# A change to a kernel

A Trainium2 kernel in raw Bass. Each change is traced through the code before it is run; then its result is given, and at the end why.

## The inputs

From the reference program:

~~~python
kernel_name = 'mk_metaformer_d1_conv_nchw384_r2_16ce35'
~~~

The reference program's inputs, by name, type and shape:

~~~text
x: float32 [16, 192, 32, 32]
L0_conv_temperature: float32 [8, 1, 1]
L0_conv_qkv_w: float32 [576, 192]
L0_conv_qkv_b: float32 [576]
L0_conv_proj_w: float32 [192, 192]
L0_conv_proj_b: float32 [192]
L0_ffn_gate_w: float32 [192, 4]
L0_ffn_gate_b: float32 [4]
L0_ffn_w1: float32 [4, 192, 768]
L0_ffn_b1: float32 [4, 768]
L0_ffn_w2: float32 [4, 768, 192]
L0_ffn_b2: float32 [4, 192]
~~~

## The kernel

This version passes the check below. Parts that the changes do not touch are left out, as marked.

~~~python
from contextlib import ExitStack
import concourse.bass as bass
from concourse import mybir
F32 = mybir.dt.float32
F16 = mybir.dt.float16
I32 = mybir.dt.int32
ALU = mybir.AluOpType
ACT = mybir.ActivationFunctionType
AX = mybir.AxisListType
B, C, NTOK = 16, 192, 1024
NH, HD = 8, 24
P = 128
HC = C // 2
NT = NTOK // P
HALF = 512
QKV = 3 * C
QCOLS = QKV // 2
NE, HID = 4, 4 * C
# ... lines 19 to 25 stand in the diff
QRING = 2
LN1_EPS, LN2_EPS, NORM_EPS = 1e-6, 1e-5, 1e-12
MAGIC = 1597463007.0
PRODUCTS = [(0, 0, P), (1, 1, P), (2, 2, P), (0, 3, P), (1, 4, 64)]
class Steps:
    def __init__(self, eng, sem, base=0):
        self.eng, self.sem, self.base, self.n = eng, sem, base, 0
    def mark(self, ins):
        ins.then_inc(self.sem, 1)
        self.n += 1
        return self.n
    def wait(self, n):
        self.eng.wait_ge(self.sem, self.base + n)
    def now(self, ins):
        self.wait(self.mark(ins))
def rsqrt(eng, steps, v, y, t):
    steps.now(eng.tensor_scalar(t.bitcast(I32), v.bitcast(I32), 1, None, ALU.logical_shift_right))
    steps.now(eng.tensor_scalar(y.bitcast(I32), t.bitcast(I32), -1.0, MAGIC, ALU.mult, ALU.add))
    for _ in range(3):
# ... lines 45 to 51 stand in the diff
    steps.mark(eng.tensor_scalar(mean, mean, 0.5, 0.0, ALU.mult, ALU.add))
# ... lines 53 to 112 stand in the diff
    def sem(name):
        return ctx.enter_context(nc.semaphore(name))
    x_img = x.rearrange("b (k c) h w -> b c k (h w)", k=2)
    x1_img = x1_tokens.rearrange("(b t p) c -> b p t c", p=P, t=NT)
    ident = sb("ident", [P, P])
    ident16 = sb("ident16", [P, P], F16)
    w_qkv = sb("w_qkv", [P, 5, QKV], F16)
    w_proj = sb("w_proj", [HC, 2, C])
    bias_qkv = sb("bias_qkv", [P, QKV])
    bias_proj = sb("bias_proj", [P, C])
    temps = sb("temps", [P, NH])
    shift = sb("shift", [P, 2, NH])
    x_in = sb("x_in", [HC, 2, NTOK])
    x_tok = sb("x_tok", [P, NT, C])
    x_res = sb("x_res", [P, 2, NT, C])
    stats = sb("stats", [P, NT, 6])
    mean = sb("mean", [P, NT])
    var = sb("var", [P, NT])
    rstd = sb("rstd", [P, NT])
    tmp8 = sb("tmp8", [P, NT])
    xn = sb("xn", [P, C])
    xn_split = sb("xn_split", [P, 2, 2 * C], F16)
    xn_t = sb("xn_t", [P, 2, 3, P], F16)
    qk = sb("qk", [P, NT, 2 * NH, HD])
    qk_sq = sb("qk_sq", [P, 2 * NH, HD])
# ... lines 138 to 144 stand in the diff
    probs = sb("probs", [P, PRING, NTOK])
    o_sb = sb("o_sb", [P, 2, 2, NTOK])
    o_norm = sb("o_norm", [P, 2, C])
    o_rec = sb("o_rec", [P, NH])
    o_t = sb("o_t", [HC, 2, 2, P])
    x1 = sb("x1", [P, NT, C])
    flat = probs[:, :, :].rearrange("p r n -> p (r n)")
    w_src = flat[0:HC, 0:6 * 2 * C].rearrange("p (j c) -> p j c", j=6)
    p_src = flat[0:HC, 2304:2304 + 2 * C].rearrange("p (j c) -> p j c", j=2)
    w_f32 = flat[:, 3072:3072 + 3 * QKV].rearrange("p (s n) -> p s n", s=3)
    ps_s = ctx.enter_context(nc.psum_tensor("ps_s", [P, 2, 2, HALF], F32))
    ps_o = ctx.enter_context(nc.psum_tensor("ps_o", [P, 2, HALF], F32))
    ps_m = ctx.enter_context(nc.psum_tensor("ps_m", [P, 2, HALF], F32))
    s_const = sem("s_const")
    s_zero = sem("s_zero")
    s_x1_free = sem("s_x1_free")
# ... lines 161 to 165 left out
    with nc.Block() as block:
        @block.sync
        def _(sp):
            wv = qkv_w.rearrange("(j r) c -> r j c", r=HC)
            sp.dma_start(w_src[:, :, 0:C], wv).then_inc(s_wload, 16)
            sp.dma_start(w_src[:, :, C:2 * C], wv).then_inc(s_wload, 16)
            sp.dma_start(p_src, proj_w.rearrange("(j r) c -> r j c", r=HC)).then_inc(s_wload, 16)
            sp.dma_start(bias_qkv[:, :], qkv_b.rearrange("(a n) -> a n", a=1).to_broadcast([P, QKV])).then_inc(s_bload, 16)
            sp.dma_start(bias_proj[:, :], proj_b.rearrange("(a n) -> a n", a=1).to_broadcast([P, C])).then_inc(s_bload, 16)
            sp.dma_start(temps[:, :], temp.rearrange("h a b -> (a b) h").to_broadcast([P, NH])).then_inc(s_bload, 16)
        @block.gpsimd
        def _(pool):
            pool.memset(ident[:, :], 0.0).then_inc(s_zero, 1)
            pool.memset(ident16[:, :], 0.0).then_inc(s_zero, 1)
            pool.wait_ge(s_zero, 2)
            for m in (ident, ident16):
                pool.affine_select(out=m[:, :], in_=m[:, :], compare_op=ALU.not_equal, fill=1.0, base=0,
                                   pattern=[[-1, P]], channel_multiplier=1).then_inc(s_const, 1)
# ... lines 184 to 191 stand in the diff
            pe.wait_ge(s_const, 1)
            pe.wait_ge(s_wload, 48)
            n = 0
            for s, lo in ((0, 0), (1, P), (2, 64)):
                for j in range(6):
                    if n >= 2:
                        pe.wait_ge(s_wt_free, n - 1)
                    pe.transpose(ps_m[:, n % 2, 0:HC], w_src[:, j, lo:lo + P], ident[0:HC, 0:HC]).then_inc(s_wt, 1)
                    n += 1
            for k in range(2):
                for j in range(2):
                    pe.wait_ge(s_wt_free, n - 1)
                    pe.transpose(ps_m[0:HC, n % 2, 0:HC], p_src[:, j, k * HC:(k + 1) * HC],
                                 ident[0:HC, 0:HC]).then_inc(s_wt, 1)
                    n += 1
        @block.vector
        def _(dve):
            st = Steps(dve, s_setup)
            n = 0
            for s in range(3):
                for j in range(6):
                    dve.wait_ge(s_wt, n + 1)
                    dve.tensor_scalar(w_f32[:, s, j * HC:(j + 1) * HC], ps_m[:, n % 2, 0:HC], WSCALE, None,
                                      ALU.mult).then_inc(s_wt_free, 1)
                    n += 1
            for k in range(2):
                for j in range(2):
                    dve.wait_ge(s_wt, n + 1)
                    dve.tensor_copy(w_proj[:, k, j * HC:(j + 1) * HC],
                                    ps_m[0:HC, n % 2, 0:HC]).then_inc(s_wt_free, 1)
                    n += 1
            dve.wait_ge(s_wt_free, n)
            st.now(dve.tensor_copy(w_qkv[:, 0:3, :], w_f32))
            st.now(dve.tensor_tensor(w_qkv[:, 3, :], w_f32[:, 0, :], w_qkv[:, 0, :], ALU.subtract))
# ... lines 226 to 243 stand in the diff
    s_probs = sem("s_probs")
# ... lines 245 to 268 stand in the diff
            mm = pe.matmul(ps_s[:, u % 2, f, :], stacks[:, par, 1, h, m * P:(m + 1) * P],
                           stacks[:, par, 0, h, f * HALF:(f + 1) * HALF], start=True, stop=True)
        mm.then_inc(s_scores, 1)
    def pv(pe, img, par, k):
        p, f = k // 2, k % 2
        g, m = p // (UNITS // 4), p % (UNITS // 4) // 2
        if f == 0:
            pe.wait_ge(s_probs, UNITS * img + 2 * p + 2)
        if p % (UNITS // 4) == 0 and not (isinstance(img, int) and img == 0 and g == 0):
            pe.wait_ge(s_o, 4 * img + 2 * g + f - 1)
        for u in (2 * p, 2 * p + 1):
            j = u % GH
            mm = pe.matmul(ps_o[32 * j:32 * j + 32, f, :], v_aug[:, par, m, g * GH + j, :],
                           probs[:, u % PRING, f * HALF:(f + 1) * HALF], start=(m == 0), stop=(m == NT - 1))
        mm.then_inc(s_pv, 1)
    def products(pe, out, slot, cols):
# ... lines 285 to 295 stand in the diff
            if t == 0:
                pe.wait_ge(s_x, 16 * (img + 2))
            for k in range(2):
                mm = pe.transpose(bank[:, k * HC:(k + 1) * HC], x_in[:, k, tile], ident[0:HC, 0:HC])
        elif kind == "n":
            pe.wait_ge(s_xn, npre + t + 1)
            b16 = bank.bitcast(F16)
            for k in range(3):
# ... lines 304 to 310 stand in the diff
            if kind == "q":
                pe.wait_ge(s_qk, npre + t + 1)
            b16 = bank.bitcast(F16)
            for h in range(NH):
                mm = pe.transpose(b16[0:4 * HD, h * P:(h + 1) * P],
                                  qk_split[:, t % QRING, NH * "qk".index(kind) + h, :, :].rearrange("p a d -> p (a d)"),
                                  ident16[:, :])
        elif kind == "a":
            if t == 0:
                pe.wait_ge(s_o, 4 * img)
# ... lines 321 to 336 stand in the diff
            if u >= 3 and attend:
                pv(pe, img, par, u - 3)
# ... lines 339 to 371 stand in the diff
        elif kind == "v":
            dve.scalar_tensor_tensor(v_aug[:, nxt, t, :, 0:HD], bank[:, HC:HC + C].rearrange("p (h d) -> p h d", d=HD),
                                     1.0 / WSCALE, bias_qkv[:, 2 * C:QKV].rearrange("p (h d) -> p h d", d=HD),
# ... lines 375 to 387 stand in the diff
            dve.tensor_tensor(o_norm[:, t % 2, :].rearrange("p (h d) -> p h d", d=HD), o[:, :, 0:HD],
                              o_rec[:, :].unsqueeze(2).to_broadcast([P, NH, HD]), ALU.mult).then_inc(s_job_done, 1)
        elif kind == "b":
            dve.tensor_copy(o_t[:, t % 2, :, :].rearrange("p k n -> p (k n)"),
                            bank[0:HC, 0:2 * P]).then_inc(s_job_done, 1)
        else:
# ... lines 394 to 440 stand in the diff
            dve.wait_ge(s_xn, NT * (img + 1))
            dve.wait_ge(s_qk, NT * (img + 1))
        for u in range(UNITS):
            if u in (1, 2) and has_post(img):
                take_o(dve, img - 1, 1 - par, 1, u - 1)
# ... lines 446 to 463 stand in the diff
            assert pre.n == PRE_STEPS, (pre.n, PRE_STEPS)
    with nc.Block() as block:
        @block.sync
        def _(sp):
            sp.dma_start(x_in[:, :, :], x_img[0]).then_inc(s_x, 16)
            sp_image(sp, -1)
            sp_image(sp, 0)
            with sp.Fori(0, B // 2 - 1) as i:
                for k in range(2):
                    sp_image(sp, i * 2 + 1 + k)
            sp_image(sp, B - 1)
            sp_image(sp, B)
            sp.wait_ge(s_x1_free, 16 * (B + 1))
        @block.tensor
        def _(pe):
            pe_image(pe, -1, 1, attend=False)
            pe_image(pe, 0, 0)
            with pe.Fori(0, B // 2 - 1) as i:
                for k in range(2):
                    pe_image(pe, i * 2 + 1 + k, 1 - k)
            pe_image(pe, B - 1, 1)
# ... lines 485 to 502 stand in the diff
            dve_image(dve, 0, 0)
            with dve.Fori(0, B // 2 - 1) as i:
                for k in range(2):
                    dve_image(dve, i * 2 + 1 + k, 1 - k)
            dve_image(dve, B - 1, 1)
            dve_image(dve, B, 0, attend=False)
BT = 4
BTOK = BT * P
NBLK = B * NTOK // BTOK
STEPS = NE * NK
LAG = 2
HBUF, HSPLIT = 3, 4
MLP_PRE_STEPS = 59
SPLIT_STEPS = 7
F_AT, N_AT, G_AT = 4, 10, 14
EXP_AT, GATE_AT = 16, 17
def mlp_jobs_at(blk, n):
    post = not isinstance(blk, int) or blk >= 1
    pre = not isinstance(blk, int) or blk + 1 < NBLK
    jobs = []
    if post and F_AT <= n < F_AT + BT:
        jobs.append(("f", n - F_AT))
    if pre and N_AT <= n < N_AT + BT:
        jobs.append(("n", n - N_AT))
    if pre and n == G_AT:
        jobs.append(("g", 0))
    return jobs
def mlp_job_base(blk):
    if isinstance(blk, int) and blk <= 0:
        return (BT + 1) * (blk + 1)
    if isinstance(blk, int) and blk == NBLK:
        return mlp_job_base(blk - 1) + BT
    return 2 * (BT + 1) + (2 * BT + 1) * (blk - 1)
def mlp_phase(nc, ctx, x1_tokens, gate_w, gate_b, w1, b1, w2, b2, out):
    def sb(name, shape, dt=F32):
        return ctx.enter_context(nc.sbuf_tensor(name, shape, dt))
    def sem(name):
        return ctx.enter_context(nc.semaphore(name))
# ... lines 541 to 543 left out
    ident16 = sb("m_ident16", [P, P], F16)
    w1_sb = sb("w1_sb", [P, NE, 5, HID], F16)
    w2_sb = sb("w2_sb", [P, NE, 2, NK, C], F16)
    wg_sb = sb("wg_sb", [P, 5, NE], F16)
# ... lines 548 to 556 left out
    stats = sb("m_stats", [P, BT, 6])
    mean = sb("m_mean", [P, BT])
    var = sb("m_var", [P, BT])
# ... lines 560 to 562 left out
    xn_split = sb("m_xn_split", [P, BT, 2 * C], F16)
    xn_t = sb("m_xn_t", [P, 2, 3, BTOK], F16)
    h_f32 = sb("h_f32", [P, HBUF, BTOK])
    h_split = sb("h_split", [P, HSPLIT, 2, BTOK], F16)
# ... lines 567 to 587 left out
    with nc.Block() as block:
        @block.sync
        def _(sp):
            for e in range(NE):
                if e >= 2:
                    sp.wait_ge(s_setup, SPLIT_STEPS * (e - 1))
                for s, (lo, hi, at) in enumerate(((0, P, 0), (P, C, 0), (64, C, 0))):
                    sp.dma_start(stage1[at:at + hi - lo, e % 2, s, :], w1[e, lo:hi, :]).then_inc(s_wl[e % 2], 16)
                sp.dma_start(stage1[64:P, e % 2, 1, :], w1[e, 0:64, :]).then_inc(s_wl[e % 2], 16)
                sp.dma_start(stage2[:, e % 2, :, :], w2[e].rearrange("(k p) c -> p k c", p=P)).then_inc(s_wl[e % 2], 16)
        @block.scalar
        def _(act):
# ... lines 600 to 603 left out
            act.dma_start(bias2[:, :, :], b2.rearrange("(a e) c -> a e c", a=1).to_broadcast([P, NE, C])).then_inc(s_bl, 16)
            act.dma_start(bias_g[:, :], gate_b.rearrange("(a e) -> a e", a=1).to_broadcast([P, NE])).then_inc(s_bl, 16)
        @block.gpsimd
        def _(pool):
# ... lines 608 to 611 left out
            for m in (ident, ident16):
                pool.affine_select(out=m[:, :], in_=m[:, :], compare_op=ALU.not_equal, fill=1.0, base=0,
                                   pattern=[[-1, P]], channel_multiplier=1).then_inc(s_const, 1)
            own = Steps(pool, s_const, 2)
            for i in range(1, NE):
                own.now(pool.memset(lower[:, i, 0:i], 1.0))
            pool.memset(y_out[:, 0, 0:1], 0.0).then_inc(s_out, 16)
        @block.tensor
        def _(pe):
# ... lines 621 to 624 left out
        def _(dve):
            st = Steps(dve, s_setup)
            def split(src, parts, lows):
                st.now(dve.tensor_scalar(src, src, WSCALE, None, ALU.mult))
                st.now(dve.tensor_copy(parts, src))
                for a, hi, lo in lows:
                    st.mark(dve.tensor_tensor(lo, a, hi, ALU.subtract))
                st.wait(st.n)
# ... lines 633 to 646 left out
    s_job = sem("m_job")
    s_job_done = sem("m_job_done")
# ... lines 649 to 659 left out
    def first(blk):
        return isinstance(blk, int) and blk == -1
    def sp_block(sp, blk, img, half):
        if not isinstance(blk, int) or blk >= 1:
            sp.wait_ge(s_job_done, mlp_job_base(blk) + BT)
            sp.dma_start(out_img[img][:, :, half * BTOK:(half + 1) * BTOK], y_out[:, :, :]).then_inc(s_out, 16)
        if not isinstance(blk, int) or blk + 2 < NBLK:
            nxt = blk + 2 if isinstance(blk, int) else (blk + 2) % NBLK
            sp.wait_ge(s_acc0, blk + 2)
            sp.dma_start(x1_in[:, :, :], x1_blk[nxt]).then_inc(s_x1, 16)
    def first_product(pe, blk, par, n):
        e, k = n // NK, n % NK
        if n == 0:
            pe.wait_ge(s_job_done, mlp_job_base(blk))
        if not (isinstance(blk, int) and STEPS * blk + n < HBUF):
            pe.wait_ge(s_gelu, STEPS * blk + n - HBUF + 1)
        for i, (c, w, rows) in enumerate(PRODUCTS):
            mm = pe.matmul(ps_h[:, n % HBUF, :], w1_sb[0:rows, e, w, k * P:(k + 1) * P], xn_t[0:rows, par, c, :],
                           start=(i == 0), stop=(i == 4))
        mm.then_inc(s_w1, 1)
    def second_product(pe, blk, n):
        e, k = n // NK, n % NK
        pe.wait_ge(s_h, STEPS * blk + n + 1)
        if k == 0 and not (isinstance(blk, int) and NE * blk + e < 2):
# ... lines 684 to 692 left out
    def pe_mlp_job(pe, blk, par, base, j, job):
        kind, t = job
        if not (first(blk) and j == 0):
            pe.wait_ge(s_job_done, base + j)
        if kind == "f":
# ... lines 698 to 701 left out
        elif kind == "n":
            if t == 0:
                pe.wait_ge(s_xn, blk + 2)
            b16 = ps_j[:, :].bitcast(F16)
            for k in range(3):
                mm = pe.transpose(b16[:, k * P:(k + 1) * P], xn_split[:, t, k * P:(k + 1) * P], ident16[:, :])
        else:
            for t in range(BT):
                for i, (c, w, rows) in enumerate(PRODUCTS):
                    mm = pe.matmul(ps_j[:, t * NE:(t + 1) * NE], xn_t[0:rows, 1 - par, c, t * P:(t + 1) * P],
                                   wg_sb[0:rows, w, :], start=(i == 0), stop=(i == 4))
        mm.then_inc(s_job, 1)
    def pe_block(pe, blk, par, main=True):
        base, j = mlp_job_base(blk), 0
        for n in range(STEPS):
# ... lines 717 to 720 left out
            elif n < LAG and (not isinstance(blk, int) or blk >= 1):
                second_product(pe, blk - 1, STEPS - LAG + n)
            for job in mlp_jobs_at(blk, n):
                pe_mlp_job(pe, blk, par, base, j, job)
                j += 1
    def act_block(act, blk, main=True):
        for n in range(STEPS):
            if main:
                act.wait_ge(s_w1, STEPS * blk + n + 1)
                if not (isinstance(blk, int) and STEPS * blk + n < HBUF):
                    act.wait_ge(s_h, STEPS * blk + n - HBUF + 1)
                act.activation(h_f32[:, n % HBUF, :], ps_h[:, n % HBUF, :], ACT.Gelu, bias=bias1[:, n:n + 1],
                               scale=1.0 / WSCALE).then_inc(s_gelu, 1)
            if n == EXP_AT and (not isinstance(blk, int) or blk + 1 < NBLK):
                act.wait_ge(s_logit, blk + 2)
                act.activation(expo[:, :, :], logits[:, :, :], ACT.Exp).then_inc(s_exp, 1)
    def split_hidden(dve, blk, n, own):
        dve.wait_ge(s_gelu, STEPS * blk + n + 1)
        if not (isinstance(blk, int) and STEPS * blk + n < HSPLIT):
            dve.wait_ge(s_w2, STEPS * blk + n - HSPLIT + 1)
        own.now(dve.tensor_copy(h_split[:, n % HSPLIT, 0, :], h_f32[:, n % HBUF, :]))
        dve.tensor_tensor(h_split[:, n % HSPLIT, 1, :], h_f32[:, n % HBUF, :], h_split[:, n % HSPLIT, 0, :],
                          ALU.subtract).then_inc(s_h, 1)
    def add_expert(dve, blk, par, e, own):
        dve.wait_ge(s_w2, STEPS * blk + (e + 1) * NK)
        for t in range(BT):
            ins = dve.scalar_tensor_tensor(acc[:, par, t, :], ps_y[:, e % 2, t // 2, (t % 2) * C:(t % 2 + 1) * C],
                                           gates_w[:, par, t, e:e + 1], acc[:, par, t, :], ALU.mult, ALU.add)
            if t < BT - 1:
                own.mark(ins)
        ins.then_inc(s_acc, 1)
        dve.wait_ge(s_acc, NE * blk + e + 1)
    def mlp_dve_job(dve, blk, par, base, j, job, pre):
        kind, t = job
        dve.wait_ge(s_job, base + j + 1)
        if not (first(blk) and j == 0):
            dve.wait_ge(s_job_done, base + j)
        if kind == "f":
            if t == 0:
                dve.wait_ge(s_out, 16 * blk)
            dve.tensor_copy(y_out[:, :, t * P:(t + 1) * P],
                            ps_j[0:HC, 0:2 * P].rearrange("p (k n) -> p k n", k=2)).then_inc(s_job_done, 1)
        elif kind == "n":
            dve.tensor_copy(xn_t[:, 1 - par, :, t * P:(t + 1) * P],
                            ps_j[:, :].bitcast(F16)[:, 0:3 * P].rearrange("p (k n) -> p k n", k=3)).then_inc(s_job_done, 1)
        else:
            dve.scalar_tensor_tensor(logits[:, :, :], ps_j[:, 0:BT * NE].rearrange("p (t e) -> p t e", e=NE),
                                     1.0 / WSCALE, bias_g[:, :].unsqueeze(1).to_broadcast([P, BT, NE]),
                                     ALU.mult, ALU.add).then_inc(s_job_done, 1)
            dve.wait_ge(s_job_done, base + j + 1)
            pre.now(dve.tensor_reduce(top[:, :], logits[:, :, :], AX.X, ALU.max))
            dve.tensor_tensor(logits[:, :, :], logits[:, :, :], top[:, :].unsqueeze(2).to_broadcast([P, BT, NE]),
                              ALU.subtract).then_inc(s_logit, 1)
    def gate_weights(dve, blk, nxt, pre):
        dve.wait_ge(s_exp, blk + 2)
        dve.wait_ge(s_logit, blk + 2)
        bc = lambda v: v.unsqueeze(2).to_broadcast([P, BT, NE])
        pre.now(dve.tensor_reduce(total[:, :], expo[:, :, :], AX.X, ALU.add))
        pre.now(dve.reciprocal(total[:, :], total[:, :]))
        pre.now(dve.tensor_tensor(prob[:, :, :], expo[:, :, :], bc(total[:, :]), ALU.mult))
        p_i = prob[:, :, :].unsqueeze(3).to_broadcast([P, BT, NE, NE])
        p_j = prob[:, :, :].unsqueeze(2).to_broadcast([P, BT, NE, NE])
        pre.mark(dve.tensor_tensor(beats[:, :, :, :], p_j, p_i, ALU.is_gt))
        pre.now(dve.tensor_tensor(ties[:, :, :, :], p_j, p_i, ALU.is_equal))
        pre.now(dve.tensor_tensor(ties[:, :, :, :], ties[:, :, :, :],
                                  lower[:, :, :].unsqueeze(1).to_broadcast([P, BT, NE, NE]), ALU.mult))
        pre.now(dve.tensor_tensor(beats[:, :, :, :], beats[:, :, :, :], ties[:, :, :, :], ALU.add))
        pre.now(dve.tensor_reduce(rank[:, :, :], beats[:, :, :, :], AX.X, ALU.add))
        pre.now(dve.tensor_scalar(rank[:, :, :], rank[:, :, :], 2.0, None, ALU.is_lt))
        pre.now(dve.tensor_tensor(prob[:, :, :], prob[:, :, :], rank[:, :, :], ALU.mult))
        pre.now(dve.tensor_reduce(total[:, :], prob[:, :, :], AX.X, ALU.add))
        pre.now(dve.tensor_scalar(total[:, :], total[:, :], 1e-9, None, ALU.add))
        pre.now(dve.reciprocal(total[:, :], total[:, :]))
        pre.now(dve.tensor_tensor(gates[:, nxt, :, :], prob[:, :, :], bc(total[:, :]), ALU.mult))
        pre.now(dve.tensor_scalar(gates_w[:, nxt, :, :], gates[:, nxt, :, :], 1.0 / WSCALE, None, ALU.mult))
    def start_acc(dve, blk, nxt, t, pre):
        src = x1_in[:, t, :]
        for e in range(NE):
            ins = dve.scalar_tensor_tensor(acc[:, nxt, t, :], bias2[:, e, :], gates[:, nxt, t, e:e + 1], src,
                                           ALU.mult, ALU.add)
            src = acc[:, nxt, t, :]
# ... lines 802 to 806 left out
    def dve_block(dve, blk, par, main=True):
        base, j = mlp_job_base(blk), 0
        has_pre = not isinstance(blk, int) or blk + 1 < NBLK
        has_post = not isinstance(blk, int) or blk >= 1
        nxt = 1 - par
        pre = Steps(dve, s_pre, MLP_PRE_STEPS * (blk + 1))
        own = Steps(dve, s_own, (STEPS + NE * (BT - 1)) * blk)
        if has_post:
            own.base = own.base - (BT - 1)
        for n in range(STEPS):
            if main:
                split_hidden(dve, blk, n, own)
            if n == 2 and has_post:
                add_expert(dve, blk - 1, nxt, NE - 1, own)
            if main and n in (8, 14, 20):
                add_expert(dve, blk, par, (n - 8) // NK, own)
            if has_pre:
                if n == 3:
                    dve.wait_ge(s_x1, 16 * (blk + 2))
                    for t in range(BT):
                        pre.mark(dve.bn_stats(stats[:, t, :], x1_in[:, t, :]))
                    pre.wait(pre.n)
                if n == 4:
                    mean_and_var(dve, pre, stats, mean[:, :], var[:, :], tmp4[:, :], LN2_EPS)
                if n == 5:
                    rsqrt(dve, pre, var[:, :], rstd[:, :], tmp4[:, :])
                if n == 6:
                    if not first(blk):
                        dve.wait_ge(s_xn, blk + 1)
                    for t in range(BT):
                        pre.mark(dve.tensor_scalar(xn[:, t, :], x1_in[:, t, :], mean[:, t:t + 1],
                                                   rstd[:, t:t + 1], ALU.subtract, ALU.mult))
# ... lines 839 to 841 left out
                if n == 9:
                    dve.tensor_tensor(xn_split[:, :, C:2 * C], xn[:, :, :], xn_split[:, :, 0:C],
                                      ALU.subtract).then_inc(s_xn, 1)
            for job in mlp_jobs_at(blk, n):
                mlp_dve_job(dve, blk, par, base, j, job, pre)
                j += 1
            if has_pre:
                if n == GATE_AT:
                    gate_weights(dve, blk, nxt, pre)
                if n in (18, 19, 21, 22):
                    start_acc(dve, blk, nxt, (18, 19, 21, 22).index(n), pre)
        if has_pre:
            assert pre.n == MLP_PRE_STEPS, pre.n
    with nc.Block() as block:
        @block.sync
        def _(sp):
            sp.dma_start(x1_in[:, :, :], x1_blk[0]).then_inc(s_x1, 16)
            sp_block(sp, -1, 0, 0)
            sp_block(sp, 0, 0, 0)
# ... lines 861 to 865 left out
            sp.wait_ge(s_out, 16 * (NBLK + 1))
        @block.tensor
        def _(pe):
# ... lines 869 to 876 left out
        def _(act):
# ... lines 878 to 884 left out
        def _(dve):
# ... lines 886 to 902 left out
def kernel(**inputs):
# ... lines 904 to 908 left out
    for name in _INS:
        a = _np.ascontiguousarray(inputs[name])
        arrays[f"in_{name}_dram"] = a
        args.append(nc.dram_tensor(f"in_{name}_dram", a.shape, mybir.dt.from_np(a.dtype), kind="ExternalInput").ap())
    for i, (shape, dtype) in enumerate(_OUTS):
        dt = mybir.dt.from_np(_np.dtype(dtype))
        args.append(nc.dram_tensor(f"out_{i}_dram", shape, dt, kind="ExternalOutput").ap())
# ... lines 916 to 918 left out
~~~

## The check

Each version is built for the chip and then run in the instruction-level simulator with its race detector on. The run must end, and the outputs must be finite and agree with the reference within bounds. A version can fail by a data race, a semaphore race, a deadlock, NaN or inf, wrong values, a read of memory that it has not written, or a refusal by the build. The simulator fills memory that was never written with NaN and refuses most reads of bytes that still belong to an earlier tile.

## Change 1, to the kernel above

~~~diff
--- before.py
+++ after.py
@@ -19,7 +19,7 @@
 NK = HID // P
 WSCALE = 64.0
 EXP_RANGE = 60.0
-KROWS = 4 * HD + 1
+KROWS = 4 * HD
 GH = NH // 2
 UNITS = NH * NT
 PRING = 8
@@ -45,7 +45,7 @@
         steps.now(eng.scalar_tensor_tensor(t, y, -0.5, y, ALU.mult, ALU.mult))
         steps.now(eng.tensor_tensor(t, t, v, ALU.mult))
         steps.now(eng.scalar_tensor_tensor(y, t, 1.5, y, ALU.add, ALU.mult))
-def mean_and_var(eng, steps, stats, mean, var, t, eps):
+def mean_and_var(eng, steps, stats, mean, var, t, eps, done=None):
     steps.mark(eng.tensor_tensor(mean, stats[:, :, 1], stats[:, :, 4], ALU.add))
     steps.mark(eng.tensor_tensor(t, stats[:, :, 1], stats[:, :, 4], ALU.subtract))
     steps.now(eng.tensor_tensor(var, stats[:, :, 2], stats[:, :, 5], ALU.add))
@@ -53,60 +53,56 @@
     steps.mark(eng.tensor_scalar(t, t, 0.5, 0.0, ALU.mult, ALU.add))
     steps.now(eng.tensor_scalar(var, var, 1.0 / C, eps, ALU.mult, ALU.add))
     steps.now(eng.tensor_tensor(t, t, t, ALU.mult))
-    steps.now(eng.tensor_tensor(var, var, t, ALU.add))
+    last = eng.tensor_tensor(var, var, t, ALU.add)
+    if done is None:
+        steps.now(last)
+    else:
+        last.then_inc(done, 1)
 def post_order():
     out = []
     for r in range(NT + 2):
         out += [(k, r - lag) for lag, k in enumerate("abc") if 0 <= r - lag < NT]
     return out
 ROUND0, ROUND = 13, 5
-POST_SLOTS = [(2, 3, 4), (0, 2), (0, 2), (0, 2), (0, 2), (0, 2), (0, 2), (0, 2), (0, 1)]
+POST_SLOTS = [(1, 3, 4), (1, 3, 4)] + [(3, 4)] * (NT - 1)
 def unit_jobs():
     post = iter(post_order())
     jobs = {u: [("x", u)] for u in range(NT)}
-    for u in range(NT, ROUND0):
-        jobs[u] = [next(post)]
-    jobs[ROUND0 - 1].append(("n", 0))
-    for r in range(NT + 1):
+    jobs.update({u: [next(post)] for u in range(NT, ROUND0 - 1)})
+    jobs[ROUND0 - 1] = [("n", 0)]
+    for r in range(NT + 2):
         u = ROUND0 + ROUND * r
+        jobs.update({u + v: [] for v in range(ROUND)})
         if r < NT:
-            jobs[u] = [("u", r)]
-            jobs[u + 1] = [("v", r)]
+            jobs[u].append(("u", r))
+            jobs[u + 1].append(("v", r))
+        if r >= 2:
+            jobs[u].append(("q", r - 2))
+            jobs[u + 2].append(("k", r - 2))
         if r + 1 < NT:
-            jobs[u + 2] = [("n", r + 1)]
-        if r > 0:
-            jobs[u + 3] = [("q", r - 1)]
-            jobs[u + 4] = [("k", r - 1)]
-        for v in POST_SLOTS[r]:
-            jobs.setdefault(u + v, []).insert(0, next(post))
-    assert next(post, None) is None
+            jobs[u + 2].append(("n", r + 1))
+        for v in POST_SLOTS[r] if r <= NT else ():
+            jobs[u + v].append(next(post))
+    assert next(post, None) is None and jobs[ROUND0 + ROUND * (NT + 1) + 2][-1] == ("k", NT - 1)
     return jobs
 JOBS = unit_jobs()
-NPRE = sum(k not in "abc" for js in JOBS.values() for k, _ in js)
-NPOST = sum(k in "abc" for js in JOBS.values() for k, _ in js)
-POOL_STEPS = 8 + 2 * NT
-PRE_STEPS = 64
+ON_SCALAR = "qkn"
+PRE_STEPS = 63
 POST_STEPS = 8
-def job_base(img):
-    if isinstance(img, int) and img <= 0:
-        return NPRE * (img + 1)
-    if isinstance(img, int) and img == B:
-        return job_base(B - 1) + NPOST
-    return 2 * NPRE + (NPRE + NPOST) * (img - 1)
 def has_pre(img):
     return not isinstance(img, int) or img + 1 < B
 def has_post(img):
     return not isinstance(img, int) or img >= 1
 def jobs_at(img, u):
     return [(k, t) for k, t in JOBS.get(u, []) if (has_post(img) if k in "abc" else has_pre(img))]
-def job_index(img, key):
-    n = 0
-    for u in range(UNITS):
-        for j in jobs_at(img, u):
-            if j == key:
-                return n
-            n += 1
-    raise KeyError(key)
+def jobs_of(img):
+    return [j for u in range(UNITS) for j in jobs_at(img, u)]
+def count(jobs, scalar=None):
+    return sum(scalar is None or (k in ON_SCALAR) == scalar for k, _ in jobs)
+def jobs_before(img, scalar=None):
+    if isinstance(img, int) and img <= 1 or isinstance(img, int) and img == B:
+        return sum(count(jobs_of(i), scalar) for i in range(-1, img))
+    return jobs_before(1, scalar) + count(jobs_of(2), scalar) * (img - 1)
 def attention_phase(nc, ctx, x, temp, qkv_w, qkv_b, proj_w, proj_b, x1_tokens):
     def sb(name, shape, dt=F32):
         return ctx.enter_context(nc.sbuf_tensor(name, shape, dt))
@@ -138,7 +134,6 @@
     sumsq = sb("sumsq", [P, NT, 2 * NH])
     inv_norm = sb("inv_norm", [P, NT, 2 * NH])
     minus_half = sb("minus_half", [P, 2 * NH])
-    head_scale = sb("head_scale", [P, 2 * NH])
     qk_split = sb("qk_split", [P, QRING, 2 * NH, 4, HD], F16)
     v_aug = sb("v_aug", [P, 2, NT, NH, 32])
     stacks = sb("stacks", [KROWS, 2, 2, NH, NTOK], F16)
@@ -184,8 +179,6 @@
             own = Steps(pool, s_const, 2)
             own.now(pool.memset(v_aug[:, :, :, :, HD:HD + 1], 1.0))
             own.now(pool.memset(v_aug[:, :, :, :, HD + 1:32], 0.0))
-            for par in range(2):
-                own.now(pool.memset(stacks[KROWS - 1:KROWS, par, 0, :, :], 1.0))
             pool.memset(x1[:, 0, 0:1], 0.0).then_inc(s_x1_free, 16)
         @block.tensor
         def _(pe):
@@ -226,18 +219,14 @@
             st.now(dve.tensor_tensor(w_qkv[0:64, 4, :], w_f32[0:64, 1, :], w_qkv[0:64, 1, :], ALU.subtract))
             dve.wait_ge(s_bload, 48)
             st.now(dve.memset(minus_half[:, :], -0.5))
-            st.now(dve.memset(head_scale[:, :], 1.0))
-            st.now(dve.tensor_copy(head_scale[:, 0:NH], temps[:, :]))
             st.now(dve.tensor_scalar(shift[:, 0, :], temps[:, :], -1.0, None, ALU.mult))
             st.now(dve.tensor_tensor(shift[:, 1, :], shift[:, 0, :], temps[:, :], ALU.max))
             st.now(dve.tensor_scalar(shift[:, 0, :], shift[:, 1, :], -EXP_RANGE, 0.0, ALU.add, ALU.max))
             st.now(dve.tensor_scalar(shift[:, 1, :], shift[:, 0, :], -1.0, None, ALU.mult))
-            for par in range(2):
-                st.now(dve.tensor_copy(stacks[KROWS - 1:KROWS, par, 1, :, :],
-                                       shift[KROWS - 1:KROWS, 1, :].unsqueeze(2).to_broadcast([1, NH, NTOK])))
     s_x = sem("s_x")
     s_job = sem("s_job")
     s_job_done = sem("s_job_done")
+    s_job_act = sem("s_job_act")
     s_xn = sem("s_xn")
     s_qk = sem("s_qk")
     s_scores = sem("s_scores")
@@ -245,24 +234,32 @@
     s_pv = sem("s_pv")
     s_o = sem("s_o")
     s_pre = sem("s_pre")
-    s_pool = sem("s_pool")
+    s_var = sem("s_var")
     s_rstd = sem("s_rstd")
+    s_res = sem("s_res")
     s_sumsq = sem("s_sumsq")
     s_inv = sem("s_inv")
     s_post = sem("s_post")
+    def wait_taken(eng, img, job):
+        n = job if isinstance(job, int) else jobs_of(img).index(job)
+        if n < 0:
+            img, n = img - 1, n + len(jobs_of(img - 1))
+        scalar = jobs_of(img)[n][0] in ON_SCALAR
+        eng.wait_ge(s_job_act if scalar else s_job_done,
+                    jobs_before(img, scalar) + count(jobs_of(img)[:n + 1], scalar))
     def sp_image(sp, img):
         if not isinstance(img, int) or img + 2 < B:
-            sp.wait_ge(s_job, job_base(img) + job_index(img, ("x", NT - 1)) + 1)
+            sp.wait_ge(s_job, jobs_before(img) + jobs_of(img).index(("x", NT - 1)) + 1)
             nxt = img + 2 if isinstance(img, int) else (img + 2) % B
             sp.dma_start(x_in[:, :, :], x_img[nxt]).then_inc(s_x, 16)
         if has_post(img):
-            sp.wait_ge(s_job_done, job_base(img) + job_index(img, ("c", NT - 1)) + 1)
+            wait_taken(sp, img, ("c", NT - 1))
             sp.dma_start(x1_img[img - 1], x1[:, :, :]).then_inc(s_x1_free, 16)
     def scores(pe, img, par, u):
         g, m, j = u // (UNITS // 2), u % (UNITS // 2) // GH, u % GH
         h = g * GH + j
         if u == 0:
-            pe.wait_ge(s_job_done, job_base(img))
+            wait_taken(pe, img, -1)
         if not (isinstance(img, int) and UNITS * img + u < 2):
             pe.wait_ge(s_probs, UNITS * img + (u - 1))
         for f in range(2):
@@ -285,11 +282,11 @@
         for i, (c, w, rows) in enumerate(PRODUCTS):
             mm = pe.matmul(out, xn_t[0:rows, slot, c, :], w_qkv[0:rows, w, cols], start=(i == 0), stop=(i == 4))
         return mm
-    def pe_job(pe, img, par, base, n, job):
+    def pe_job(pe, img, par, n, job):
         kind, t = job
         bank = ps_m[:, n % 2, :]
         if not (isinstance(img, int) and img == -1 and n < 2):
-            pe.wait_ge(s_job_done, base + n - 1)
+            wait_taken(pe, img, n - 2)
         tile = slice(t * P, (t + 1) * P)
         npre = NT * (img + 1)
         if kind == "x":
@@ -304,7 +301,7 @@
                 mm = pe.transpose(b16[:, k * P:(k + 1) * P], xn_split[:, t % 2, k * P:(k + 1) * P], ident16[:, :])
         elif kind in "uv":
             if kind == "u":
-                pe.wait_ge(s_job_done, base + job_index(img, ("n", t)) + 1)
+                wait_taken(pe, img, ("n", t))
             off = QCOLS * "uv".index(kind)
             mm = products(pe, bank[:, 0:QCOLS], t % 2, slice(off, off + QCOLS))
         elif kind in "qk":
@@ -321,16 +318,16 @@
             for g in range(2):
                 mm = pe.transpose(bank[:, g * P:(g + 1) * P], o_sb[:, 1 - par, g, tile], ident[:, :])
         elif kind == "b":
-            pe.wait_ge(s_job_done, base + job_index(img, ("a", t)) + 1)
+            wait_taken(pe, img, ("a", t))
             for k in range(2):
                 mm = pe.transpose(bank[0:HC, k * P:(k + 1) * P], o_norm[:, t % 2, k * HC:(k + 1) * HC], ident[:, :])
         else:
-            pe.wait_ge(s_job_done, base + job_index(img, ("b", t)) + 1)
+            wait_taken(pe, img, ("b", t))
             for k in range(2):
                 mm = pe.matmul(bank[:, 0:C], o_t[:, t % 2, k, :], w_proj[:, k, :], start=(k == 0), stop=(k == 1))
         mm.then_inc(s_job, 1)
     def pe_image(pe, img, par, attend=True):
-        base, n = job_base(img), 0
+        n = 0
         for u in range(UNITS):
             if attend:
                 scores(pe, img, par, u)
@@ -339,33 +336,45 @@
             elif u < 3 and has_post(img):
                 pv(pe, img - 1, 1 - par, UNITS - 3 + u)
             for job in jobs_at(img, u):
-                pe_job(pe, img, par, base, n, job)
+                pe_job(pe, img, par, n, job)
                 n += 1
-    def act_image(act, img):
+    def act_image(act, img, par, attend=True):
+        n = 0
         for u in range(UNITS):
-            act.wait_ge(s_scores, UNITS * img + u + 1)
-            if not (isinstance(img, int) and UNITS * img + u < PRING):
-                act.wait_ge(s_pv, UNITS * img + 2 * ((u - PRING) // 2) + 2)
-            act.activation(probs[:, u % PRING, :], ps_s[:, u % 2, :, :].rearrange("p f n -> p (f n)"),
-                           ACT.Exp).then_inc(s_probs, 1)
+            if attend:
+                act.wait_ge(s_scores, UNITS * img + u + 1)
+                if not (isinstance(img, int) and UNITS * img + u < PRING):
+                    act.wait_ge(s_pv, UNITS * img + 2 * ((u - PRING) // 2) + 2)
+                h = u // (UNITS // 2) * GH + u % GH
+                act.activation(probs[:, u % PRING, :], ps_s[:, u % 2, :, :].rearrange("p f n -> p (f n)"),
+                               ACT.Exp, bias=shift[:, 1, h:h + 1], scale=temps[:, h:h + 1]).then_inc(s_probs, 1)
+            for kind, t in jobs_at(img, u):
+                if kind in ON_SCALAR:
+                    act.wait_ge(s_job, jobs_before(img) + n + 1)
+                if kind == "n":
+                    act.activation(xn_t[:, t % 2, :, :].rearrange("p k n -> p (k n)"),
+                                   ps_m[:, n % 2, :].bitcast(F16)[:, 0:3 * P], ACT.Copy).then_inc(s_job_act, 1)
+                elif kind in "qk":
+                    act.activation(stacks[:, 1 - par, "qk".index(kind), :, t * P:(t + 1) * P],
+                                   ps_m[:, n % 2, :].bitcast(F16)[0:KROWS, :].rearrange("p (h n) -> p h n", h=NH),
+                                   ACT.Copy).then_inc(s_job_act, 1)
+                n += 1
     def take_o(dve, img, par, g, f):
         dve.wait_ge(s_pv, UNITS * img + UNITS // 2 * (g + 1) - 1 + f)
         dve.tensor_copy(o_sb[:, par, g, f * HALF:(f + 1) * HALF], ps_o[:, f, :]).then_inc(s_o, 1)
-    def dve_job(dve, img, par, base, n, job, pre, post):
+    def dve_job(dve, img, par, n, job, pre, post):
         kind, t = job
+        done = jobs_before(img, False) + count(jobs_of(img)[:n], False)
         bank = ps_m[:, n % 2, :]
-        dve.wait_ge(s_job, base + n + 1)
+        dve.wait_ge(s_job, jobs_before(img) + n + 1)
         if not (isinstance(img, int) and img == -1 and n == 0):
-            dve.wait_ge(s_job_done, base + n)
+            dve.wait_ge(s_job_done, done)
         nxt = 1 - par
         if kind == "x":
+            if t == 0 and not (isinstance(img, int) and img == -1):
+                dve.wait_ge(s_res, img + 1)
             dve.bn_stats(stats[:, t, :], bank[:, 0:C])
             dve.tensor_copy(x_tok[:, t, :], bank[:, 0:C]).then_inc(s_job_done, 1)
-        elif kind == "n":
-            dve.tensor_copy(xn_t[:, t % 2, :, :].rearrange("p k n -> p (k n)"),
-                            bank.bitcast(F16)[:, 0:3 * P]).then_inc(s_job_done, 1)
-            if t + 2 < NT:
-                split_rows(dve, img, t + 2, pre)
         elif kind == "u":
             dve.scalar_tensor_tensor(qk[:, t, :, :].rearrange("p h d -> p (h d)")[:, 0:QCOLS], bank[:, 0:QCOLS],
                                      1.0 / WSCALE, bias_qkv[:, 0:QCOLS], ALU.mult, ALU.add).then_inc(s_job_done, 1)
@@ -375,13 +384,6 @@
                                      ALU.mult, ALU.add)
             dve.scalar_tensor_tensor(qk[:, t, :, :].rearrange("p h d -> p (h d)")[:, QCOLS:2 * C], bank[:, 0:HC],
                                      1.0 / WSCALE, bias_qkv[:, QCOLS:2 * C], ALU.mult, ALU.add).then_inc(s_job_done, 1)
-            dve.wait_ge(s_job_done, base + n + 1)
-            pre.now(dve.tensor_tensor(qk_sq[:, :, :], qk[:, t, :, :], qk[:, t, :, :], ALU.mult))
-            dve.tensor_reduce(sumsq[:, t, :], qk_sq[:, :, :], AX.X, ALU.add).then_inc(s_sumsq, 1)
-            dve.wait_ge(s_sumsq, NT * (img + 1) + t + 1)
-        elif kind in "qk":
-            dve.tensor_copy(stacks[0:4 * HD, nxt, "qk".index(kind), :, t * P:(t + 1) * P],
-                            bank.bitcast(F16)[0:4 * HD, :].rearrange("p (h n) -> p h n", h=NH)).then_inc(s_job_done, 1)
         elif kind == "a":
             o = bank[:, 0:2 * P].rearrange("p (h d) -> p h d", d=32)
             post.now(dve.reciprocal(o_rec[:, :], o[:, :, HD]))
@@ -394,47 +396,54 @@
             if t == 0:
                 dve.wait_ge(s_x1_free, 16 * img)
             dve.tensor_tensor(x1[:, t, :], bank[:, 0:C], x_res[:, nxt, t, :], ALU.add).then_inc(s_job_done, 1)
-            if has_pre(img):
-                dve.wait_ge(s_job_done, base + n + 1)
-                residual(dve, nxt, t, pre)
-    def residual(dve, nxt, t, pre):
-        pre.now(dve.tensor_tensor(x_res[:, nxt, t, :], x_tok[:, t, :], bias_proj[:, :], ALU.add))
     def split_rows(dve, img, t, pre):
         if t == 0:
             dve.wait_ge(s_rstd, img + 2)
         else:
             dve.wait_ge(s_xn, NT * (img + 1) + t)
+        if t >= 2:
+            wait_taken(dve, img, ("n", t - 2))
         pre.now(dve.tensor_scalar(xn[:, :], x_tok[:, t, :], mean[:, t:t + 1], rstd[:, t:t + 1],
                                   ALU.subtract, ALU.mult))
         pre.now(dve.tensor_copy(xn_split[:, t % 2, 0:C], xn[:, :]))
         dve.tensor_tensor(xn_split[:, t % 2, C:2 * C], xn[:, :], xn_split[:, t % 2, 0:C],
                           ALU.subtract).then_inc(s_xn, 1)
-    def split_heads(dve, img, t, pre):
-        s = t % QRING
-        dve.wait_ge(s_inv, NT * (img + 1) + t + 1)
-        pre.now(dve.tensor_tensor(qk[:, t, :, :], qk[:, t, :, :],
-                                  inv_norm[:, t, :].unsqueeze(2).to_broadcast([P, 2 * NH, HD]), ALU.mult))
-        q, k = qk[:, t, 0:NH, :], qk[:, t, NH:2 * NH, :]
-        q2 = q.unsqueeze(2).to_broadcast([P, NH, 2, HD])
-        k2 = k.unsqueeze(2).to_broadcast([P, NH, 2, HD])
-        qs, ks = qk_split[:, s, 0:NH, :, :], qk_split[:, s, NH:2 * NH, :, :]
-        pre.mark(dve.tensor_copy(qs[:, :, 0:4:2, :], q2))
-        pre.now(dve.tensor_copy(ks[:, :, 0:2, :], k2))
-        pre.mark(dve.tensor_tensor(qs[:, :, 1:4:2, :], q2, qs[:, :, 0:4:2, :], ALU.subtract))
-        dve.tensor_tensor(ks[:, :, 2:4, :], k2, ks[:, :, 0:2, :], ALU.subtract).then_inc(s_qk, 1)
-    def pool_image(pool, img):
-        own = Steps(pool, s_pool, POOL_STEPS * (img + 1))
-        pool.wait_ge(s_job_done, job_base(img) + job_index(img, ("x", NT - 1)) + 1)
-        mean_and_var(pool, own, stats, mean[:, :], var[:, :], tmp8[:, :], LN1_EPS)
+    def head_norms(dve, img, t, pre):
+        wait_taken(dve, img, ("v", t))
+        if not (isinstance(img, int) and img == -1 and t == 0):
+            dve.wait_ge(s_sumsq, NT * (img + 1) + t)
+        pre.now(dve.tensor_tensor(qk_sq[:, :, :], qk[:, t, :, :], qk[:, t, :, :], ALU.mult))
+        dve.tensor_reduce(sumsq[:, t, :], qk_sq[:, :, :], AX.X, ALU.add).then_inc(s_sumsq, 1)
+    def split_heads(dve, img, t, pre, part):
+        q2, k2 = (qk[:, t, NH * i:NH * (i + 1), :].unsqueeze(2).to_broadcast([P, NH, 2, HD]) for i in range(2))
+        qs, ks = (qk_split[:, t % QRING, NH * i:NH * (i + 1), :, :] for i in range(2))
+        if part == 0:
+            dve.wait_ge(s_inv, NT * (img + 1) + t + 1)
+            pre.now(dve.scalar_tensor_tensor(qk[:, t, :, :],
+                                             inv_norm[:, t, :].unsqueeze(2).to_broadcast([P, 2 * NH, HD]),
+                                             1.0 / NORM_EPS, qk[:, t, :, :], ALU.min, ALU.mult))
+        elif part == 1:
+            if t >= QRING:
+                wait_taken(dve, img, ("k", t - QRING))
+            pre.mark(dve.tensor_copy(qs[:, :, 0:4:2, :], q2))
+            pre.now(dve.tensor_copy(ks[:, :, 0:2, :], k2))
+            pre.mark(dve.tensor_tensor(qs[:, :, 1:4:2, :], q2, qs[:, :, 0:4:2, :], ALU.subtract))
+        else:
+            dve.tensor_tensor(ks[:, :, 2:4, :], k2, ks[:, :, 0:2, :], ALU.subtract).then_inc(s_qk, 1)
+    def pool_image(pool, img, par):
+        pool.wait_ge(s_var, img + 2)
         pool.tensor_tensor(rstd[:, :], var[:, :], minus_half[:, 0:NT], ALU.pow).then_inc(s_rstd, 1)
         for t in range(NT):
             pool.wait_ge(s_sumsq, NT * (img + 1) + t + 1)
-            inv = inv_norm[:, t, :]
-            own.now(pool.tensor_tensor(inv, sumsq[:, t, :], minus_half[:, :], ALU.pow))
-            own.now(pool.tensor_scalar(inv, inv, 1.0 / NORM_EPS, 0.0, ALU.min, ALU.add))
-            pool.tensor_tensor(inv, inv, head_scale[:, :], ALU.mult).then_inc(s_inv, 1)
+            pool.tensor_tensor(inv_norm[:, t, :], sumsq[:, t, :], minus_half[:, :], ALU.pow).then_inc(s_inv, 1)
+        if has_post(img):
+            wait_taken(pool, img, ("c", NT - 1))
+        else:
+            wait_taken(pool, img, ("x", NT - 1))
+        pool.tensor_tensor(x_res[:, 1 - par, :, :], x_tok[:, :, :],
+                           bias_proj[:, :].unsqueeze(1).to_broadcast([P, NT, C]), ALU.add).then_inc(s_res, 1)
     def dve_image(dve, img, par, attend=True):
-        base, n = job_base(img), 0
+        n = 0
         pre = Steps(dve, s_pre, PRE_STEPS * (img + 1))
         post = Steps(dve, s_post, POST_STEPS * (img - 1))
         if has_pre(img) and not (isinstance(img, int) and img == -1):
@@ -446,18 +455,23 @@
             if u in (33, 34) and attend:
                 take_o(dve, img, par, 0, u - 33)
             for job in jobs_at(img, u):
-                dve_job(dve, img, par, base, n, job, pre, post)
+                if job[0] not in ON_SCALAR:
+                    dve_job(dve, img, par, n, job, pre, post)
                 n += 1
             if has_pre(img):
+                if u == NT:
+                    wait_taken(dve, img, ("x", NT - 1))
+                    mean_and_var(dve, pre, stats, mean[:, :], var[:, :], tmp8[:, :], LN1_EPS, s_var)
                 if u == ROUND0 - 2:
                     for t in range(2):
                         split_rows(dve, img, t, pre)
-                t, v = divmod(u - ROUND0, ROUND)
-                if v == 1 and 1 <= t <= NT:
-                    split_heads(dve, img, t - 1, pre)
-        if has_pre(img) and not has_post(img):
-            for t in range(NT):
-                residual(dve, 1 - par, t, pre)
+                r, v = divmod(u - ROUND0, ROUND)
+                if v == 1 and 0 <= r < NT:
+                    head_norms(dve, img, r, pre)
+                if v == 2 and 0 <= r and r + 2 < NT:
+                    split_rows(dve, img, r + 2, pre)
+                if v in (0, 3, 4) and 0 < r <= NT:
+                    split_heads(dve, img, r - 1, pre, (0, 3, 4).index(v))
         if has_post(img):
             assert post.n == POST_STEPS, post.n
         if has_pre(img):
@@ -485,18 +499,19 @@
             pe_image(pe, B, 0, attend=False)
         @block.scalar
         def _(act):
-            act_image(act, 0)
+            act_image(act, -1, 1, attend=False)
+            act_image(act, 0, 0)
             with act.Fori(0, B // 2 - 1) as i:
                 for k in range(2):
-                    act_image(act, i * 2 + 1 + k)
-            act_image(act, B - 1)
+                    act_image(act, i * 2 + 1 + k, 1 - k)
+            act_image(act, B - 1, 1)
         @block.gpsimd
         def _(pool):
-            pool_image(pool, -1)
-            pool_image(pool, 0)
+            pool_image(pool, -1, 1)
+            pool_image(pool, 0, 0)
             with pool.Fori(0, B // 2 - 1) as i:
                 for k in range(2):
-                    pool_image(pool, i * 2 + 1 + k)
+                    pool_image(pool, i * 2 + 1 + k, 1 - k)
         @block.vector
         def _(dve):
             dve_image(dve, -1, 1, attend=False)
~~~

### Trace

1. The diff in order.
- KROWS 97 becomes 96. `stacks` loses the ones row and the shift row.
- `mean_and_var` gains `done`, so its last instruction may increment another semaphore.
- The job schedule is rewritten. `ON_SCALAR = "qkn"`, PRE_STEPS is 63, and `jobs_of`, `count` and `jobs_before` are new.
- `head_scale` and the two constant-row fills go.
- Semaphores `s_job_act`, `s_var`, `s_res` are new and `s_pool` goes. `wait_taken` replaces index sums.
- ACT takes over PSUM evacuation of n, q and k, and its Exp gains `bias=shift`, `scale=temps`.
- DVE takes over the LN1 statistics. `split_rows`, `head_norms` and `split_heads` move.
- Pool now writes `x_res` whole, incrementing `s_res`.

2. Schedule. For u=8..11 there are 4 post jobs, and the slots hold 3+3+2*8-2=20 more, giving 24 = 3*8. n(0) sits at u=12, and u(r), v(r) at 13+5r and 14+5r. n(r+1) is at 15+5r. For r=9, q7 is at 58 and k7 at 60, which meets the assert. All keys stay below 64.

3. Step counts. `mean_and_var` with `done` counts 7. `split_rows` gives 2*8=16, `head_norms` 8, and `split_heads` (1+3)*8=32. The sum is 63, equal to PRE_STEPS. The MLP call passes no `done` and keeps 8.

4. Does `wait_taken` compute right across image edges? For img=1 written as a loop expression with n=0, index -2 of a full image is q7. The value is jobs_before(1) minus the ACT jobs after q7, which is q7 of image 0, since both lists end q7, k7. For img=B, `jobs_of(B-1)` holds post jobs only, so index -1 is c7 on `s_job_done`, with jobs_before(15) = first two images + 14 full ones. Correct.

5. PSUM banks. PE at job n waits for job n-2 to be taken on whichever engine takes it, and each taker waits `s_job` at n+1. Bank n%2 therefore never has a writer and a reader together, and ACT and DVE work on the two different banks.

6. Could SBUF slots be overwritten early? `xn_t[t%2]`: ACT writes n(t+2) after PE's n(t+2), which follows u(t), v(t) in PE order; the Trainium skill's TensorE page states that matmuls complete in program order. `xn_split`: `wait_taken(dve, img, ("n", t - 2))`. `qk_split`: `wait_taken(dve, img, ("k", t - QRING))`, and q precedes k on ACT. `stacks[:, 1 - par]` is written only after PE's q job, behind all scores of the former image. `scores` at u=0 waits the last ACT job, k7; k7 needed `s_qk`, which DVE gives after v7, so `v_aug` is covered too. These close.

7. Deadlock. `split_rows` of t=r+2 at u=15+5r waits n(r), issued at 10+5r. `split_heads` part 2 of t=r-1 runs at 17+5r and PE needs it at 18+5r. Part 1 at 16+5r waits k(r-3), issued at 10+5r. ACT runs Exp u before the jobs of u, and PE emits scores u before the jobs of u. Every wait points to earlier work, so no cycle appears.

8. Arithmetic. The old score was temp*(q·k) + shift; the new Exp has scale `temps[:, h]` and bias `shift[:, 1, h]`, with h = u//32*4 + u%4 as in `scores`. Min at 1e12 is now fused ahead of the multiply. Both operands were filled in the earlier block. The values agree.

9. LN1 chain. DVE waits x7, computes var, increments `s_var`; Pool waits img+2 (1 for img=-1), then gives `s_rstd`, which `split_rows` at t=0 waits for. `s_sumsq` and `s_inv` run the same way: `head_norms` waits v(t) and the former reduction, so `qk_sq` is safe.

10. `x_res`, whose writer moved from DVE to Pool. Pool in image img writes `x_res[:, 1 - par, :, :]` after c7 of that image (x7 for -1 and 0), so older readers are done. The data are for image img+1, read by DVE in c jobs of image img+2:
`dve.tensor_tensor(x1[:, t, :], bank[:, 0:C], x_res[:, nxt, t, :], ALU.add)`.
What orders that read after Pool's write? The c job waits `s_job`, `s_job_done` and `s_x1_free`, none of them signalled by that write. The only wait on `s_res` in the diff is in the x job at t=0: `dve.wait_ge(s_res, img + 1)`. The semaphore is new, so no unseen unchanged line can name it.

11. First trip: Pool(-1) sets `s_res` to 1. DVE image 0 at x0 waits 1, and image 1 reads. Closed. Middle: Pool(5) sets 7, DVE image 6 waits 7, image 7 reads. Closed.

12. Last trips, B=16. Pool runs -1, 0, then 1..14, so `s_res` ends at 16. Pool(14) makes the sixteenth increment and its output is read by DVE in image 16. x jobs exist only where `has_pre(img)`, that is img+1 < 16, so the last x0 is in image 14 and waits for 15, covering Pool(13). Images 15 and 16 have no x job. No instruction waits for 16.

13. Could another path cover it? Pool(14)'s addition is Pool's last instruction in the block; its `s_rstd` and `s_inv` increments come before it. The architecture page of the Trainium skill says engines run in parallel and synchronise only through semaphores. PE, ACT and SP never wait on `s_res` either. The block's end lies after DVE image 16. So the write of `x_res[:, 1]` in Pool(14) (par 0) and the reads of slot 1 by c0..c7 in image 16 (par 0, nxt 1) touch the same bytes unordered. In the former code `residual` was on DVE with its own `pre.now`, so the ordering went away with the move.

14. `x_tok` has the same pair of engines, but its rewrite in image img+1 sits behind the `s_res` wait at x0, and no rewrite follows Pool(14). Closed.

15. Weighing. Schedule, counts, banks and slots hold. In time, Pool's addition would normally finish a whole image before DVE reads it, so the numbers would be right, but no happens-before edge exists. A race detector that follows semaphores should report the `x_res` access in image B as a data race on every schedule.

Verdict before the run: it fails with a data race (chance of passing: 12 in 100).

### Result

The version failed with a data race.

~~~text
RaceCondition: Single-core race (core 0)
READ(x_res) without proper synchronization with prior op WRITE(x_res) which is Pool instruction #173, but this READ is only synchronized with Pool instructions through #172.
Prior Instruction I-5447 :  PL TensorTensor wait:S[s_job_done]>=R[Pool_tmp_5444] out=[dt.float32@x_res_set+1536:[[3072, 128], [1, 1536]]] in=[dt.float32@x_tok_set:[[1536, 128], [1, 1536]], dt.float32@bias_proj_set:[[192, 128], [0, 8], [1, 192]]] op=AluOpType.add  update:S[s_res]++1
Current Instruction I-7573 : DVE TensorTensor wait:S[s_x1_free]>=256 out=[dt.float32@x1_set:[[1536, 128], [1, 192]]] in=[dt.float32@ps_m_set+512:[[1024, 128], [1, 192]], dt.float32@x_res_set+1536:[[3072, 128], [1, 192]]] op=AluOpType.add  update:S[s_job_done]++1
~~~

## Trying a fix

Steps 10 to 13 found this. Offset 1536 in `x_res` is slot 1, and `s_x1_free` >= 256 is 16 * 16, so the DVE read is c0 of image 16. Pool #173 is the addition of Pool(14), whose sixteenth `s_res` increment nobody awaits. The reader must await it.

~~~diff
--- before.py
+++ after.py
@@ -396,4 +396,5 @@
             if t == 0:
                 dve.wait_ge(s_x1_free, 16 * img)
+                dve.wait_ge(s_res, img)
             dve.tensor_tensor(x1[:, t, :], bank[:, 0:C], x_res[:, nxt, t, :], ALU.add).then_inc(s_job_done, 1)
     def split_rows(dve, img, t, pre):
~~~

Pool(img - 2) brings `s_res` to img, so c0 of image img now follows exactly the write it reads, 16 in image 16. Later c jobs follow in DVE order. Pool's addition in image img - 2 needs only c7 or x7 of that image, so no cycle arises, and an early extra increment comes after the counted ones. `PRE_STEPS` and space are unchanged. The x0 wait still guards `x_tok`. A hidden fault behind image 16 is the remaining risk, a small one. Chance of passing: 93 in 100.

The patched version passed the check.

The run confirms that the awaited count removes the race and that nothing else fails; the patched version was not run on a chip. The patch cures the fault. In images 1 to 15 the x0 waits already cover it, so the new order is in image 16 alone, and no part of the change is given up. The forecast's "needs only c7 or x7 of that image" is false: Pool also passes the `s_var` and `s_sumsq` waits first.

## Why change 1 failed

The deciding rule is that a wait orders a read after the increments it asks for, not after a later one. The Trainium skill's architecture page says that engines synchronise only through semaphores and calls unsynchronised access to the same memory a real hazard.

Before the change, `residual` ran on DVE, and its `pre.now` waited on completion.

Whether a chip would read stale bytes is not run: about an image of work lies between the two.

The trace in hindsight. Step 12 decided it, and step 13 named the pair of images.

One slip, in step 7: "waits n(r), issued at 10+5r" fails for r=0, since n(0) is at u=12, not 10. It is still before the wait at u=15, so the deadlock finding stands.

The deciding recounts in steps 2 to 4 hold: 24 post jobs, 63 pre steps, and the `wait_taken` values at the edges.

The patched version's pass agrees with steps 2 to 9 and 14 on the remaining risks in the simulator. Step 15's remark that the numbers would normally be right is a guess about timing, not run.

To carry over. When a producer moves to another engine and its completion wait sits in a job that exists only in some iterations, compare the last increment with the largest value waited for before the final read.
